# A change to a kernel

A Trainium2 kernel in raw Bass. Each change is traced through the code before it is run; then its result is given, and at the end why.

## The inputs

From the reference program:

~~~python
kernel_name = 'mk_gps_d1_gnn_r8_83e2a5'
~~~

The reference program's inputs, by name, type and shape:

~~~text
x: float32 [12500, 256]
src: int32 [200000]
dst: int32 [200000]
edge_weight: float32 [200000]
L0_gnn_weight: float32 [256, 256]
L0_mix_Wq: float32 [256, 256]
L0_mix_bq: float32 [256]
L0_mix_Wk: float32 [256, 256]
L0_mix_bk: float32 [256]
L0_mix_Wv: float32 [256, 256]
L0_mix_bv: float32 [256]
L0_mix_Wo: float32 [256, 256]
L0_mix_bo: float32 [256]
L0_mix_W1: float32 [256, 1024]
L0_mix_b1: float32 [1024]
L0_mix_W2: float32 [1024, 256]
L0_mix_b2: float32 [256]
L0_mix_ln1_g: float32 [256]
L0_mix_ln1_b: float32 [256]
L0_mix_ln2_g: float32 [256]
L0_mix_ln2_b: float32 [256]
L0_ffn_sW1: float32 [256, 256]
L0_ffn_sb1: float32 [256]
L0_ffn_sW2: float32 [256, 128]
L0_ffn_sb2: float32 [128]
L0_ffn_sW3: float32 [128, 256]
L0_ffn_sb3: float32 [256]
L0_ffn_eW1: float32 [4, 256, 128]
L0_ffn_eb1: float32 [4, 128]
L0_ffn_eW2: float32 [4, 128, 64]
L0_ffn_eb2: float32 [4, 64]
L0_ffn_eW3: float32 [4, 64, 256]
L0_ffn_eb3: float32 [4, 256]
L0_ffn_gW: float32 [256, 4]
L0_ffn_gb: float32 [4]
~~~

## The kernel

This version passes the check below. Parts that the changes do not touch are left out, as marked.

~~~python
from contextlib import ExitStack
import concourse.bass as bass
from concourse import mybir
ALU = mybir.AluOpType
ACT = mybir.ActivationFunctionType
AX = mybir.AxisListType
F32, BF16, I32 = mybir.dt.float32, mybir.dt.bfloat16, mybir.dt.int32
N, D, E = 12500, 256, 200000
T = 125
NT = N // T
P = 128
H2 = D // P
HEADS, DH = 8, 32
HPH = P // DH
FF = 1024
FC = FF // P
NE, EH2 = 4, 64
LN_EPS = 1e-5
KVW = P + HPH
COLS = E // T
RB, ST = 10, 4
SUPER = RB * ST
SUPERS = COLS // SUPER
BLOCKS = COLS // RB
CAP = 36
RW = 2
ROW = CAP * RW
MARK = 256.0
LOW = 7
CH = 18
ENDS = (4, 9, 13, 18)
SPAN = 10
SLOTS = CH * P
REGION = SLOTS + 64
RECORDS = NT * REGION
ZEROS = REGION * RW // 4
TURN_A = 5
TURNS_A = NT // TURN_A
PER_TURN = 2 * ST
SPREAD = (2, 2, 2, 1, 1)
A_FRONT, A_STEPS = 25, 25
STEPS, LATE_STEPS = 48, 70
# ... lines 43 to 45 left out
    def __init__(self, engine, sem, base=0):
        self.engine, self.sem, self.base, self.n = engine, sem, base, 0
    def issue(self, instruction):
        self.n += 1
        instruction.then_inc(self.sem, 1)
    def settle(self):
        self.engine.wait_ge(self.sem, self.base + self.n)
    def then(self, instruction):
        self.issue(instruction)
        self.settle()
def build(nc, x, src, dst, edge_weight, Wg, Wq, bq, Wk, bk, Wv, bv, Wo, bo, W1, b1, W2, b2, g1, be1, g2, be2,
          sW1, sb1, sW2, sb2, sW3, sb3, eW1, eb1, eW2, eb2, eW3, eb3, gW, gb, out):
    ctx = ExitStack()
    with ctx:
        def sb(name, shape, dt=F32):
            return ctx.enter_context(nc.sbuf_tensor(name, shape, dt))
        def sem(name):
            return ctx.enter_context(nc.semaphore(name))
        def sems(name, n):
            return [sem(f"{name}{i}") for i in range(n)]
        banks = [ctx.enter_context(nc.psum_tensor(f"bank{i}", [P, 512], F32)) for i in range(8)]
        support_d = nc.dram_tensor("support_rows", [N, D], F32, kind="Internal").ap()
        xn_d = nc.dram_tensor("xn_rows", [N, D], F32, kind="Internal").ap()
        mix_d = nc.dram_tensor("mixed_rows", [N, D], F32, kind="Internal").ap()
        q_d = nc.dram_tensor("q_phi", [NT, P, H2 * T], F32, kind="Internal").ap()
        table_d = nc.dram_tensor("edge_table", [RECORDS, RW], F32, kind="Internal").ap()
# ... lines 72 to 89 left out
        iota_n = sb("iota_n", [P, T])
# ... lines 91 to 93 left out
        before = sb("before", [T, T], BF16)
# ... lines 95 to 102 left out
        WORK = 54 * 1024 // 4
        GENERAL = 30 * 256
# ... lines 105 to 152 left out
        equal = carve([P, CH, T], F32, acc_flat_p)
        recs = [carve([P, CH, RW], F32, acc_flat_p) for _ in range(2)]
        pair_i, rel_i = (carve([P, CH], I32, acc_flat_p) for _ in range(2))
        gidx = [carve([P, CH], I32, acc_flat_p) for _ in range(2)]
        rel_f = [carve([P, CH], F32, acc_flat_p) for _ in range(2)]
# ... lines 158 to 172 left out
        logit, soft, chosen, rank4 = (carve([T, NE]) for _ in range(4))
# ... lines 174 to 202 left out
        kvb_made, fold_ps, v_step = sem("kvb_made"), sem("fold_ps"), sem("v_step")
        recs_in, landed, q_in, xr_in, xo_in = (sems("recs_in", 2), sems("landed", 8), sems("q_in", 2), sems("xr_in", 2),
                                               sems("xo_in", 2))
        mix_stored, out_stored = sems("mix_stored", 2), sems("out_stored", 2)
        at_ps, at_made, atT_ps, atT_made, wo_ps, r1_made, x1_made, rows_ps_T, x1T_made, h_ps, h_made, ff_ps, r2_made = (
            sem(n) for n in ("at_ps", "at_made", "atT_ps", "atT_made", "wo_ps", "r1_made", "x1_made", "rows_ps_T",
                             "x1T_made", "h_ps", "h_made", "ff_ps", "r2_made"))
        acc_made, gidx_made, eq_made, onehot_made, chunk_ps, agg_read = (sem(n) for n in (
            "acc_made", "gidx_made", "eq_made", "onehot_made", "chunk_ps", "agg_read"))
        yn_made, yT_made, s1_ps, e1_ps, l1_made, l2_ps, s2_made, l2_made, l3_ps, l3_read, gate_read, res_made = (
            sem(n) for n in ("yn_made", "yT_made", "s1_ps", "e1_ps", "l1_made", "l2_ps", "s2_made", "l2_made", "l3_ps",
                             "l3_read", "gate_read", "res_made"))
        logits_made, gexp_go, gexp_made = sem("logits_made"), sem("gexp_go"), sem("gexp_made")
# ... lines 216 to 232 left out
        MAGIC = 12582912.0
        with nc.Block() as block:
            @block.sync
            def _(sp):
                for a, d in ((src_i, src), (dst_i, dst), (wgt, edge_weight)):
                    sp.dma_start(a, d.rearrange("(p c) -> p c", p=T)).then_inc(edges_in, 16)
                for a, d in blocks + broadcasts:
                    sp.dma_start(a, d).then_inc(loads, 16)
                with nc.allow_non_contiguous_dma(reason="bias columns, once"):
                    for a, d in columns:
                        sp.dma_start(a, d).then_inc(loads, 16)
                for s, n in ((rank_read[0], 1), (rank_read[1], 1), (kphi_made, 1), (qphi_made, 1), (sup_read, 1),
                             (kv_read, 1), (kv_added, 1), (sup_stored[0], 16), (sup_stored[1], 16), (q_stored[0], 16),
                             (q_stored[1], 16), (place_made, 1), (row_made, 1), (late_step, 1), (wide_read, 1)):
                    sp.sem_inc(s, n)
                for j in range(TURN_A):
                    sp.sem_inc(xn_stored[j], 16)
                sp.wait_ge(loads, 16 * n_loads)
# ... lines 251 to 290 left out
            def _(dve):
                s = Steps(dve, dve_step)
                dve.wait_ge(made, 4)
                s.issue(dve.tensor_copy(iota_b[:, :], iota_i[:, 0:NT]))
                s.issue(dve.tensor_copy(row_i[0], region_i))
                s.issue(dve.memset(most, 0.0))
                dve.wait_ge(edges_in, 48)
                s.then(dve.tensor_scalar(grp, src_i, -float(T // 2), 1.0 / T, ALU.add, ALU.mult))
                s.then(dve.tensor_scalar(grp, grp, MAGIC, None, ALU.add))
                s.then(dve.tensor_scalar(grp, grp, -MAGIC, None, ALU.add))
                s.issue(dve.tensor_copy(grp_b, grp))
                s.then(dve.scalar_tensor_tensor(rel, grp, -float(T), src_i, ALU.mult, ALU.add))
                s.issue(dve.scalar_tensor_tensor(rec[:, :, 0], dst_i, float(1 << LOW), rel, ALU.mult, ALU.add))
                s.then(dve.tensor_copy(rec[:, :, 1], wgt))
# ... lines 305 to 319 left out
            def _(sp):
                def turn(a, u, packs=True, last=False):
                    i = 2 * a + u
                    for j in range(TURN_A):
                        t = TURN_A * i + j
                        sp.wait_ge(xn_made, t + 1)
                        sp.dma_start(xn_d[bass.ds(t * T, T), :], xn[j]).then_inc(xn_stored[j], 16)
                        if not last:
                            sp.dma_start(xt[j], x[bass.ds((t + TURN_A) * T, T), :]).then_inc(x_in[j], 16)
                    for j in range(TURN_A):
                        t, v = TURN_A * i + j, (TURN_A * u + j) % 2
                        sp.wait_ge(sup_read, t + 2)
                        sp.dma_start(support_d[bass.ds(t * T, T), :], sup[v]).then_inc(sup_stored[v], 16)
                        sp.wait_ge(qphi_made, t + 2)
                        sp.dma_start(q_d[bass.ds(t, 1)].rearrange("t p c -> (t p) c"), qphi[v]).then_inc(q_stored[v], 16)
                for j in range(TURN_A):
                    sp.dma_start(xt[j], x[j * T:(j + 1) * T, :]).then_inc(x_in[j], 16)
                first_pass(sp, turn)
                for v in range(2):
                    sp.wait_ge(sup_stored[v], 16 * (NT // 2) + 16)
                    sp.wait_ge(q_stored[v], 16 * (NT // 2) + 16)
                for j in range(TURN_A):
                    sp.wait_ge(xn_stored[j], 16 * TURNS_A + 16)
            @block.gpsimd
            def _(pool):
                with pool.Fori(0, BLOCKS // PER_TURN) as i:
                    for q in range(PER_TURN):
                        m = PER_TURN * i + q
                        pool.wait_ge(scattered, 16 * m + 16)
                        pool.wait_ge(staged, m + 1)
                        pool.wait_ge(row_made, m + 1)
                        pool.sem_inc(pool_go, 1)
                        pool.indirect_dma_start(table_d, bass.IndirectOffsetOnAxis(row_i[q][:, 0:1], 0),
                                                stage[q % 4][:, 0:ROW], None).then_inc(scattered, 16)
                pool.wait_ge(scattered, 16 * BLOCKS + 16)
# ... lines 355 to 634 left out
                        q = slice(h * DH, (h + 1) * DH)
                        dve.tensor_copy(kvb[q, f, q], kv_sum[f][q, q]).then_inc(kvb_made, 1)
                        dve.tensor_copy(kvb[q, f, P + h:P + h + 1], kv_sum[f][q, P:P + 1]).then_inc(kvb_made, 1)
        FIRST, LAST = -4, NT + 2
        LOOP = range(2, NT - 4)
        steps_done = [0]
        def real(t):
            return not isinstance(t, int) or 0 <= t < NT
        def need(engine, semaphore, value):
            if not (isinstance(value, int) and value <= 0):
                engine.wait_ge(semaphore, value)
        def pipeline(engine, step):
            for k in range(FIRST, LOOP.start):
                step(k, k // 2, k % 2)
            with engine.Fori(LOOP.start // 2, LOOP.stop // 2) as i:
                for h in range(2):
                    step(2 * i + h, i, h)
            for k in range(LOOP.stop, LAST):
                step(k, k // 2, k % 2)
        agg = [banks[h][0:T, 0:D] for h in range(2)]
        ff_ps_rows, xT_cols, yT_cols = banks[2][0:T, 0:D], banks[2][:, 0:H2 * T], banks[2][:, H2 * T:2 * H2 * T]
        wo_rows, shared_ps = banks[5][0:T, 0:D], banks[5][0:T, 0:D]
        s1_cols, s2_cols, e_cols = banks[5][:, 0:H2 * T], banks[5][:, 0:T], banks[6]
        expert_ps = [banks[6 + e // 2][0:T, e % 2 * D:(e % 2 + 1) * D] for e in range(NE)]
# ... lines 659 to 661 left out
        rstd = [root3[:, c:c + 1] for c in range(3)]
        def store_result(sp, t, h, count):
            sp.wait_ge(res_made, count)
            sp.dma_start(out[bass.ds(t * T, T), :], res[h]).then_inc(out_stored[h], 16)
        def first_shared(pe, n):
            for m in range(H2):
                for f in range(H2):
                    mm = pe.matmul(s1_cols[:, m * T:(m + 1) * T], sw1[:, f, m * P:(m + 1) * P],
                                   yT[:, f * T:(f + 1) * T], start=f == 0, stop=f == H2 - 1)
            mm.then_inc(s1_ps, 1)
            for f in range(H2):
                mm = pe.matmul(logits_rows, yT[:, f * T:(f + 1) * T], gw[:, f, :], start=f == 0, stop=f == H2 - 1)
            mm.then_inc(logits_made, 1)
        def first_experts(pe, n):
            for e in range(NE):
                for f in range(H2):
                    mm = pe.matmul(e_cols[:, e * T:(e + 1) * T], ew1[:, f, e, :], yT[:, f * T:(f + 1) * T],
                                   start=f == 0, stop=f == H2 - 1)
            mm.then_inc(e1_ps, 1)
        def second_layers(pe, n):
            pe.wait_ge(l1_made, n + 1)
            for m in range(H2):
                pe.matmul(s2_cols, sw2[:, m, :], s1T[:, m, :], start=m == 0, stop=m == H2 - 1)
            for e in range(NE):
                mm = pe.matmul(e_cols[0:EH2, e * T:(e + 1) * T], ew2[:, e, :], e1T[:, e, :], start=True, stop=True)
            mm.then_inc(l2_ps, 1)
        def third_layers(pe, n):
            pe.wait_ge(l2_made, n + 1)
            pe.matmul(shared_ps, s2T, sw3[:, :], start=True, stop=True)
            for e in range(NE):
                mm = pe.matmul(expert_ps[e], e2T[:, e, :], ew3[:, e, :], start=True, stop=True)
            mm.then_inc(l3_ps, 1)
        def first_hidden(act, n):
            act.wait_ge(s1_ps, n + 1)
            for m in range(H2):
                act.activation(s1T[:, m, :], s1_cols[:, m * T:(m + 1) * T], ACT.Relu, bias=sb1c[:, m:m + 1])
            act.wait_ge(e1_ps, n + 1)
            for e in range(NE):
                mm = act.activation(e1T[:, e, :], e_cols[:, e * T:(e + 1) * T], ACT.Relu, bias=eb1c[:, e:e + 1])
            mm.then_inc(l1_made, 1)
        def second_hidden(act, n):
            act.wait_ge(l2_ps, n + 1)
            need(act, l3_ps, n)
            act.activation(s2T, s2_cols, ACT.Relu, bias=sb2c[:, 0:1]).then_inc(s2_made, 1)
            for e in range(NE):
                mm = act.activation(e2T[0:EH2, e, :], e_cols[0:EH2, e * T:(e + 1) * T], ACT.Relu, bias=eb2c[:, e:e + 1])
            mm.then_inc(l2_made, 1)
        def gate_exp(act, count):
            act.wait_ge(gexp_go, count)
            act.activation(soft, soft, ACT.Exp).then_inc(gexp_made, 1)
        def row_stats(s, dve, c, source):
            s.then(dve.bn_stats(stats3[:, c, :], source))
            dve.sem_inc(gate, 1)
            s.issue(dve.bn_aggr(mean_var3[:, c, :], stats3[:, c, :]))
        def roots(s, dve, between):
            s.settle()
            s.then(dve.tensor_scalar(var3, mean_var3[:, :, 1], LN_EPS, None, ALU.add))
            s.then(dve.tensor_scalar(t3.bitcast(I32), var3.bitcast(I32), 1, None, ALU.logical_shift_right))
            s.issue(dve.tensor_scalar(root3.bitcast(I32), t3.bitcast(I32), -1.0, float(0x5F3759DF), ALU.mult, ALU.add))
            for step, three in enumerate((3.0, 12.0, 768.0)):
                if between:
                    between[step]()
                s.settle()
                s.then(dve.tensor_tensor(t3, root3, root3, ALU.mult))
                s.then(dve.tensor_tensor(t3, t3, var3, ALU.mult))
                s.issue(dve.scalar_tensor_tensor(root3, t3, -three, root3, ALU.add, ALU.mult))
            s.settle()
            s.then(dve.tensor_scalar(root3, root3, -1.0 / 8192.0, None, ALU.mult))
        def normal_rows(s, dve, n, h):
            dve.tensor_scalar(yn, xs[h], mv_mean[2], rstd[2], ALU.subtract, ALU.mult).then_inc(yn_made, 1)
        def largest(s, dve):
            s.issue(dve.tensor_reduce(gstat[:, 0:1], logit, AX.X, ALU.max))
        def ask_exp(s, dve):
            s.settle()
            dve.tensor_scalar(soft, logit, gstat[:, 0:1], None, ALU.subtract).then_inc(gexp_go, 1)
        def total_exp(s, dve, count):
            dve.wait_ge(gexp_made, count)
            s.settle()
            s.then(dve.tensor_reduce(gstat[:, 1:2], soft, AX.X, ALU.add))
            s.issue(dve.reciprocal(gstat[:, 2:3], gstat[:, 1:2]))
        mine = logit.unsqueeze(2).to_broadcast([T, NE, NE])
        others = logit.unsqueeze(1).to_broadcast([T, NE, NE])
        def route_first(s, dve, n):
            dve.wait_ge(logits_made, n + 1)
            dve.tensor_tensor(logit, logits_rows, gbr[:, :], ALU.add).then_inc(gate_read, 1)
            dve.wait_ge(gate_read, n + 1)
            largest(s, dve)
            ask_exp(s, dve)
        def route_gates(s, dve, n):
            total_exp(s, dve, 2 * n + 1)
            s.settle()
            s.then(dve.tensor_scalar(logit, soft, gstat[:, 2:3], None, ALU.mult))
            largest(s, dve)
            ask_exp(s, dve)
        def route_ranks(s, dve):
            s.issue(dve.tensor_tensor(beats, others, mine, ALU.is_gt))
            s.then(dve.tensor_tensor(ties, others, mine, ALU.is_equal))
            s.then(dve.tensor_tensor(ties, ties, tiebreak[:, :, :], ALU.mult))
            s.then(dve.tensor_tensor(beats, beats, ties, ALU.add))
            s.then(dve.tensor_reduce(rank4, beats, AX.X, ALU.add))
            s.issue(dve.tensor_scalar(chosen, rank4, 1.5, None, ALU.is_lt))
        def route_weights(s, dve, n, h):
            dve.wait_ge(gexp_made, 2 * n + 2)
            s.settle()
            s.then(dve.tensor_tensor(soft, soft, chosen, ALU.mult))
            total_exp(s, dve, 2 * n + 2)
            s.settle()
            s.issue(dve.tensor_scalar(gwt[h], soft, gstat[:, 2:3], None, ALU.mult))
        def combine(s, dve, n, h, use):
            dve.wait_ge(l3_ps, n + 1)
            need(dve, out_stored[h], use)
            s.settle()
            s.issue(dve.tensor_tensor(res[h], shared_ps, xs[h], ALU.add))
            for e in range(NE):
                s.settle()
                s.issue(dve.scalar_tensor_tensor(res[h], expert_ps[e], gwt[h][:, e:e + 1], res[h], ALU.mult, ALU.add))
            s.settle()
            dve.sem_inc(l3_read, 1)
            dve.sem_inc(res_made, 1)
        with nc.Block() as block:
            @block.sync
            def _(sp):
                regions = table_d.rearrange("(t n) w -> t n w", n=REGION)
                def step(k, i, h):
                    if real(k + 2):
                        need(sp, onehot_made, CH * (k + 1))
                        sp.dma_start(recs[h].rearrange("p c w -> p (c w)"),
                                     regions[bass.ds(k + 2, 1), 0:SLOTS, :].rearrange("t (p c) w -> (t p) (c w)", c=CH)
                                     ).then_inc(recs_in[h], 16)
                    if real(k + 4):
                        need(sp, at_ps, k + 3)
                        sp.dma_start(qT[h], q_d[bass.ds(k + 4, 1)].rearrange("t p c -> (t p) c")).then_inc(q_in[h], 16)
                    if real(k + 2):
                        need(sp, r1_made, k + 1)
                        sp.dma_start(xr[h], xn_d[bass.ds((k + 2) * T, T), :]).then_inc(xr_in[h], 16)
                    if real(k + 1):
                        need(sp, acc_made, k)
                        sp.dma_start(xo[1 - h], x[bass.ds((k + 1) * T, T), :]).then_inc(xo_in[1 - h], 16)
                    if real(k):
                        sp.wait_ge(acc_made, k + 1)
                        sp.dma_start(mix_d[bass.ds(k * T, T), :], mixed[h]).then_inc(mix_stored[h], 16)
                    if real(k - 2):
                        store_result(sp, k - 2, h, k - 1)
                pipeline(sp, step)
                for h in range(2):
                    sp.wait_ge(mix_stored[h], 16 * (NT // 2))
                    sp.wait_ge(out_stored[h], 16 * (NT // 2))
            @block.gpsimd
            def _(pool):
                def gathers(g, i, h):
                    for q in range(4):
                        if q == 0:
                            pool.wait_ge(gidx_made, g + 1)
                        need(pool, chunk_ps, CH * (g - 2) + ENDS[q] if not isinstance(g, int) or g > 1 else 0)
                        pool.sem_inc(pool_go, 1)
                        for c in range(ENDS[q - 1] if q else 0, ENDS[q]):
                            pool.indirect_dma_start(rowbuf[h][c], None, support_d,
                                                    bass.IndirectOffsetOnAxis(gidx[h][:, c:c + 1], 0)
                                                    ).then_inc(landed[4 * h + q], 16)
                for g in range(2):
                    gathers(g, 0, g)
                with pool.Fori(1, NT // 2) as i:
                    for h in range(2):
                        gathers(2 * i + h, i, h)
            @block.tensor
            def _(pe):
                def sum_chunks(k, i, h, chunks):
                    if not real(k):
                        return
                    for c in chunks:
                        q = sum(c >= end for end in ENDS)
                        if c == 0 or c in ENDS:
                            size = ENDS[q] - (ENDS[q - 1] if q else 0)
                            pe.wait_ge(landed[4 * h + q], 16 * size * i + 16 * size)
                        if c == 0:
                            need(pe, agg_read, k - 1)
                        pe.wait_ge(onehot_made, CH * k + c + 1)
                        pe.matmul(agg[h], onehot[h][c], rowbuf[h][c], start=c == 0, stop=c == CH - 1).then_inc(chunk_ps, 1)
                def turn_rows(k):
                    if real(k + 1):
                        pe.wait_ge(x1_made, k + 2)
                    if real(k - 1):
                        pe.wait_ge(yn_made, k)
                    if real(k):
                        pe.wait_ge(r2_made, k + 1)
                    if real(k + 1):
                        for f in range(H2):
                            mm = pe.transpose(xT_cols[:, f * T:(f + 1) * T], x1[:, f * P:(f + 1) * P], ident[0:T, 0:T])
                    if real(k - 1):
                        for f in range(H2):
                            mm = pe.transpose(yT_cols[:, f * T:(f + 1) * T], yn[:, f * P:(f + 1) * P], ident[0:T, 0:T])
                    if real(k + 1) or real(k - 1):
                        mm.then_inc(rows_ps_T, 1)
                def widen(t):
                    pe.wait_ge(x1T_made, t + 1)
                    need(pe, h_made, t)
                    for m in range(FC):
                        for f in range(H2):
                            mm = pe.matmul(banks[3 + m // 4][:, m % 4 * T:(m % 4 + 1) * T], w1[:, f, m * P:(m + 1) * P],
                                           x1T[:, f * T:(f + 1) * T], start=f == 0, stop=f == H2 - 1)
                        if m % 4 == 3:
                            mm.then_inc(h_ps, 1)
                def narrow(t):
                    pe.wait_ge(h_made, t + 1)
                    need(pe, yT_made, t - 1)
                    for m in range(FC):
                        mm = pe.matmul(ff_ps_rows, hT[:, m, :], w2[:, m, :], start=m == 0, stop=m == FC - 1)
                    mm.then_inc(ff_ps, 1)
# ... lines 870 to 875 left out
                def turn_attention(t):
                    pe.wait_ge(at_made, t + 1)
                    for f in range(H2):
                        mm = pe.transpose(atT_cols[:, f * T:(f + 1) * T], at[:, f * P:(f + 1) * P], ident[0:T, 0:T])
                    mm.then_inc(atT_ps, 1)
                def project(t):
                    pe.wait_ge(atT_made, t + 1)
                    for f in range(H2):
                        mm = pe.matmul(wo_rows, atT[:, f * T:(f + 1) * T], wo[:, f, :], start=f == 0, stop=f == H2 - 1)
                    mm.then_inc(wo_ps, 1)
                def step(k, i, h):
                    sum_chunks(k, i, h, range(0, 6))
                    if real(k + 1):
                        pe.wait_ge(r1_made, k + 2)
                    if real(k + 2):
                        pe.wait_ge(at_made, k + 3)
                    if real(k - 2):
                        third_layers(pe, k - 2)
                    turn_rows(k)
                    sum_chunks(k, i, h, range(6, 8))
                    if real(k + 1):
                        widen(k + 1)
                    if real(k - 1):
                        pe.wait_ge(yT_made, k)
                        need(pe, l3_read, k - 1)
                        first_shared(pe, k - 1)
                        first_experts(pe, k - 1)
                    if real(k + 1):
                        narrow(k + 1)
                    if real(k + 2):
                        if real(k - 1):
                            pe.wait_ge(gate_read, k)
                        turn_attention(k + 2)
                    sum_chunks(k, i, h, range(8, 11))
                    if real(k - 1):
                        second_layers(pe, k - 1)
                    sum_chunks(k, i, h, range(11, 14))
                    if real(k + 2):
                        need(pe, s2_made, k)
                        project(k + 2)
                    if real(k + 3):
                        if real(k + 2):
                            pe.wait_ge(atT_made, k + 3)
                        attend(k + 3, (k + 3) // 2 if isinstance(k, int) else i + 1 + h, 1 - h)
                    sum_chunks(k, i, h, range(14, CH))
# ... lines 921 to 923 left out
            def _(act):
                def scale(k, h, chunks):
                    if not real(k + 1):
                        return
                    for c in chunks:
                        if c == 0:
                            act.wait_ge(eq_made, k + 2)
                            need(act, chunk_ps, CH * k)
                        act.activation(onehot[1 - h][c], equal[:, c, :], ACT.Copy,
                                       scale=recs[1 - h][:, c, 1:2]).then_inc(onehot_made, 1)
                def hidden(t, half):
                    act.wait_ge(h_ps, 2 * t + half + 1)
                    if half == 0:
                        need(act, ff_ps, t)
                    for m in range(half * FC // 2, (half + 1) * FC // 2):
                        mm = act.activation(hT[:, m, :], banks[3 + half][:, m % 4 * T:(m % 4 + 1) * T], ACT.Relu,
                                            bias=b1c[:, m:m + 1])
                    if half:
                        mm.then_inc(h_made, 1)
                def step(k, i, h):
                    if real(k + 1) or real(k - 1):
                        act.wait_ge(rows_ps_T, k + 2)
                    if real(k + 1):
                        act.copy(x1T, xT_cols).then_inc(x1T_made, 1)
                    if real(k - 1):
                        act.copy(yT, yT_cols).then_inc(yT_made, 1)
                    if real(k + 1):
                        hidden(k + 1, 0)
                        hidden(k + 1, 1)
                    if real(k - 1):
                        first_hidden(act, k - 1)
                        gate_exp(act, 2 * (k - 1) + 1)
                    scale(k, h, range(0, 9))
                    if real(k + 2):
                        act.wait_ge(atT_ps, k + 3)
                        act.copy(atT, atT_cols).then_inc(atT_made, 1)
                    scale(k, h, range(9, 14))
                    if real(k - 1):
                        second_hidden(act, k - 1)
                        gate_exp(act, 2 * (k - 1) + 2)
                    scale(k, h, range(14, CH))
                pipeline(act, step)
            @block.vector
            def _(dve):
                def decode(s, k, h):
                    i = k // 2 if isinstance(k, int) else None
                    def record():
                        s.issue(dve.tensor_scalar(pair_i, recs[h][:, :, 0], float((N << LOW) - 1), None, ALU.min))
                    def fields():
                        s.issue(dve.tensor_scalar(rel_i, pair_i, (1 << LOW) - 1, None, ALU.bitwise_and))
                        dve.tensor_scalar(gidx[h], pair_i, LOW, None, ALU.logical_shift_right).then_inc(gidx_made, 1)
                    def place_in_tile():
                        s.issue(dve.tensor_copy(rel_f[h], rel_i))
                    return record, fields, place_in_tile
                def edge_sums(s, k, h):
                    dve.wait_ge(chunk_ps, CH * k + CH)
                    dve.wait_ge(acc_made, k + 1)
                    dve.tensor_tensor(xs[h], agg[h], mixed[h], ALU.add).then_inc(agg_read, 1)
                    dve.wait_ge(agg_read, k + 1)
                    row_stats(s, dve, 2, xs[h])
# ... lines 984 to 993 left out
                    mm.then_inc(at_made, 1)
                def step(s, k, i, h):
                    n0 = s.n
                    if real(k - 1):
                        edge_sums(s, k - 1, 1 - h)
                    more = real(k + 1)
                    if more:
                        nxt = (k + 1) // 2 if isinstance(k, int) else i + h
                        dve.wait_ge(recs_in[1 - h], 16 * nxt + 16)
                        need(dve, landed[4 * (1 - h) + 3], 16 * (CH - ENDS[2]) * nxt)
                    roots(s, dve, decode(s, k + 1, 1 - h) if more else None)
                    if more:
                        s.then(dve.scalar_tensor_tensor(r1, r1, mv_mean[0], rows["g1r"][:, :], ALU.subtract, ALU.mult))
                        dve.scalar_tensor_tensor(x1, r1, rstd[0], rows["be1r"][:, :], ALU.mult, ALU.add).then_inc(x1_made, 1)
                    if real(k - 1):
                        need(dve, rows_ps_T, k + 1)
                        normal_rows(s, dve, k - 1, 1 - h)
                    if real(k - 2):
                        combine(s, dve, k - 2, h, 16 * ((k - 2) // 2) if isinstance(k, int) else 16 * i - 16)
                    if real(k):
                        s.then(dve.scalar_tensor_tensor(r2, r2, mv_mean[1], rows["g2r"][:, :], ALU.subtract, ALU.mult))
                        need(dve, mix_stored[h], 16 * i)
                        dve.scalar_tensor_tensor(mixed[h], r2, rstd[1], xo[h], ALU.mult, ALU.add).then_inc(acc_made, 1)
                    if more:
                        need(dve, onehot_made, CH * (k + 1))
                        dve.tensor_tensor(equal, iota_n[:, :].unsqueeze(1).to_broadcast([P, CH, T]),
                                          rel_f[1 - h].unsqueeze(2).to_broadcast([P, CH, T]), ALU.is_equal
                                          ).then_inc(eq_made, 1)
                    if real(k + 2):
                        dve.wait_ge(xr_in[h], 16 * i + 32)
                        s.issue(dve.tensor_tensor(xr[h], xr[h], rows["bor"][:, :], ALU.add))
                    if more:
                        dve.wait_ge(xo_in[1 - h], 16 * nxt + 16)
                        s.issue(dve.tensor_tensor(xo[1 - h], xo[1 - h], rows["be2r"][:, :], ALU.add))
                    if real(k - 1):
                        route_first(s, dve, k - 1)
                        route_gates(s, dve, k - 1)
                        route_ranks(s, dve)
                    if more:
                        dve.wait_ge(ff_ps, k + 2)
                        dve.wait_ge(x1_made, k + 2)
                        need(dve, acc_made, k + 1)
                        dve.tensor_tensor(r2, ff_ps_rows, x1, ALU.add).then_inc(r2_made, 1)
                        dve.wait_ge(r2_made, k + 2)
                        row_stats(s, dve, 1, r2)
                    if real(k - 1):
                        route_weights(s, dve, k - 1, 1 - h)
                    if real(k + 2):
                        dve.wait_ge(wo_ps, k + 3)
                        s.settle()
                        dve.tensor_tensor(r1, wo_rows, xr[h], ALU.add).then_inc(r1_made, 1)
                        dve.wait_ge(r1_made, k + 3)
                        row_stats(s, dve, 0, r1)
                    if real(k + 3):
                        normalise_attention(s, k + 3)
                    return s.n - n0
                front = Steps(dve, v_step)
                front.issue(dve.memset(e2T[EH2:EH2 + 1, :, :], 1.0))
                front.issue(dve.memset(mean_var3, 1.0))
                front.issue(dve.tensor_tensor(rows["be1r"][:, :], rows["be1r"][:, :], rows["b2r"][:, :], ALU.add))
                front.then(dve.tensor_tensor(ew3[EH2:EH2 + 1, :, :], ew3[EH2:EH2 + 1, :, :],
                                             sb3x[EH2:EH2 + 1, :].unsqueeze(1).to_broadcast([1, NE, D]), ALU.add))
                for k in range(FIRST, LOOP.start):
# ... lines 1057 to 1066 left out
        with nc.Block() as block:
            @block.sync
            def _(sp):
                with sp.If(sp.value_load(late_i[0:1, 0:1], min_val=0, max_val=1) > 0):
                    for a, d in ((all_src, src), (all_dst, dst), (all_w, edge_weight)):
                        sp.dma_start(a, d.rearrange("(p c) -> p c", p=T)).then_inc(all_in, 16)
                    sp.dma_start(acc[:, :, :], mix_d.rearrange("(t p) d -> p t d", p=T)).then_inc(all_in, 16)
                    with sp.Fori(0, NT // 2) as i:
                        for h in range(2):
                            store_result(sp, 2 * i + h, h, NT + 2 * i + h + 1)
                    for h in range(2):
                        sp.wait_ge(out_stored[h], 16 * NT)
            @block.gpsimd
            def _(pool):
                with pool.If(pool.value_load(late_i[0:1, 0:1], min_val=0, max_val=1) > 0):
                    pool.iota(wide, pattern=[[1, SPAN * T]], base=0, channel_multiplier=0,
                              allow_small_or_imprecise_dtypes=True).then_inc(wide_made, 1)
                    pool.iota(span_o, pattern=[[SPAN * T, NT // SPAN]], base=0, channel_multiplier=0,
                              allow_small_or_imprecise_dtypes=True).then_inc(wide_made, 1)
                    with pool.Fori(0, COLS) as c:
                        pool.wait_ge(edge_made, c + 1)
                        pool.sem_inc(pool_go, 1)
                        pool.indirect_dma_start(edge_row, None, support_d, bass.IndirectOffsetOnAxis(edge_i[:, 0:1], 0)
                                                ).then_inc(edge_in, 16)
            @block.tensor
            def _(pe):
                with pe.If(pe.value_load(late_i[0:1, 0:1], min_val=0, max_val=1) > 0):
                    with pe.Fori(0, COLS) as c:
                        pe.wait_ge(edge_in, 16 * c + 16)
                        for k in range(NT // SPAN):
                            pe.wait_ge(wide_hot_made, NT // SPAN * c + k + 1)
                            pe.wait_ge(wide_read, NT // SPAN * c + k + 1)
                            for b in range(SPAN):
                                mm = pe.matmul(banks[b // 2][0:T, b % 2 * D:(b % 2 + 1) * D],
                                               wide_hot[:, b * T:(b + 1) * T], edge_row, start=True, stop=True)
                            mm.then_inc(wide_ps, 1)
                    with pe.Fori(NT, 2 * NT) as n:
                        pe.wait_ge(yn_made, n + 1)
                        for f in range(H2):
                            mm = pe.transpose(yT_cols[:, f * T:(f + 1) * T], yn[:, f * P:(f + 1) * P], ident[0:T, 0:T])
                        mm.then_inc(rows_ps_T, 1)
                        pe.wait_ge(yT_made, n + 1)
                        pe.wait_ge(l3_read, n)
                        first_shared(pe, n)
                        first_experts(pe, n)
                        pe.wait_ge(gate_read, n + 1)
                        second_layers(pe, n)
                        third_layers(pe, n)
            @block.scalar
            def _(act):
                with act.If(act.value_load(late_i[0:1, 0:1], min_val=0, max_val=1) > 0):
                    with act.Fori(NT, 2 * NT) as n:
                        act.wait_ge(rows_ps_T, n + 3)
                        act.copy(yT, yT_cols).then_inc(yT_made, 1)
                        first_hidden(act, n)
                        gate_exp(act, 2 * n + 1)
                        second_hidden(act, n)
                        gate_exp(act, 2 * n + 2)
            @block.vector
            def _(dve):
                with dve.If(dve.value_load(late_i[0:1, 0:1], min_val=0, max_val=1) > 0):
# ... lines 1128 to 1148 left out
                    with dve.Fori(0, NT // 2) as i:
                        s = Steps(dve, v_step, steps_done[0] + LATE_STEPS * i)
                        for h in range(2):
                            t = 2 * i + h
                            n = NT + t
                            dve.tensor_copy(xs[h], acc_flat[:, bass.ds(t * D, D)]).then_inc(agg_read, 1)
                            dve.wait_ge(agg_read, n + 1)
                            row_stats(s, dve, 2, xs[h])
                            roots(s, dve, None)
                            dve.wait_ge(rows_ps_T, n + 2)
                            normal_rows(s, dve, n, h)
                            route_first(s, dve, n)
                            route_gates(s, dve, n)
# ... lines 1162 to 1165 left out
_INS = ["x", "src", "dst", "edge_weight", "L0_gnn_weight", "L0_mix_Wq", "L0_mix_bq", "L0_mix_Wk", "L0_mix_bk",
# ... lines 1167 to 1170 left out
_OUTS = [((N, D), "float32")]
def kernel(**inputs):
# ... lines 1173 to 1178 left out
    for name in _INS:
        a = _np.ascontiguousarray(inputs[name])
        arrays[f"in_{name}_dram"] = a
        args.append(nc.dram_tensor(f"in_{name}_dram", a.shape, _mybir.dt.from_np(a.dtype), kind="ExternalInput").ap())
    for i, (shape, dtype) in enumerate(_OUTS):
        dt = _mybir.dt.from_np(_np.dtype(dtype))
        args.append(nc.dram_tensor(f"out_{i}_dram", shape, dt, kind="ExternalOutput").ap())
# ... lines 1186 to 1189 left out
~~~

## The check

Each version is built for the chip and then run in the instruction-level simulator with its race detector on. The run must end, and the outputs must be finite and agree with the reference within bounds. A version can fail by a data race, a semaphore race, a deadlock, NaN or inf, wrong values, a read of memory that it has not written, or a refusal by the build. The simulator fills memory that was never written with NaN and refuses most reads of bytes that still belong to an earlier tile.

## Change 1, to the kernel above

~~~diff
--- before.py
+++ after.py
@@ -635,8 +635,8 @@
                         q = slice(h * DH, (h + 1) * DH)
                         dve.tensor_copy(kvb[q, f, q], kv_sum[f][q, q]).then_inc(kvb_made, 1)
                         dve.tensor_copy(kvb[q, f, P + h:P + h + 1], kv_sum[f][q, P:P + 1]).then_inc(kvb_made, 1)
-        FIRST, LAST = -4, NT + 2
-        LOOP = range(2, NT - 4)
+        FIRST, LAST = -4, NT + 3
+        LOOP = range(4, NT - 4)
         steps_done = [0]
         def real(t):
             return not isinstance(t, int) or 0 <= t < NT
@@ -652,6 +652,7 @@
             for k in range(LOOP.stop, LAST):
                 step(k, k // 2, k % 2)
         agg = [banks[h][0:T, 0:D] for h in range(2)]
+        iota_ps = banks[0][:, D:D + T]
         ff_ps_rows, xT_cols, yT_cols = banks[2][0:T, 0:D], banks[2][:, 0:H2 * T], banks[2][:, H2 * T:2 * H2 * T]
         wo_rows, shared_ps = banks[5][0:T, 0:D], banks[5][0:T, 0:D]
         s1_cols, s2_cols, e_cols = banks[5][:, 0:H2 * T], banks[5][:, 0:T], banks[6]
@@ -691,14 +692,19 @@
             for e in range(NE):
                 mm = pe.matmul(expert_ps[e], e2T[:, e, :], ew3[:, e, :], start=True, stop=True)
             mm.then_inc(l3_ps, 1)
+        def gate_exp(act, count):
+            act.wait_ge(gexp_go, count)
+            act.activation(soft, soft, ACT.Exp).then_inc(gexp_made, 1)
         def first_hidden(act, n):
             act.wait_ge(s1_ps, n + 1)
             for m in range(H2):
                 act.activation(s1T[:, m, :], s1_cols[:, m * T:(m + 1) * T], ACT.Relu, bias=sb1c[:, m:m + 1])
+            gate_exp(act, 2 * n + 1)
             act.wait_ge(e1_ps, n + 1)
             for e in range(NE):
                 mm = act.activation(e1T[:, e, :], e_cols[:, e * T:(e + 1) * T], ACT.Relu, bias=eb1c[:, e:e + 1])
             mm.then_inc(l1_made, 1)
+            gate_exp(act, 2 * n + 2)
         def second_hidden(act, n):
             act.wait_ge(l2_ps, n + 1)
             need(act, l3_ps, n)
@@ -706,21 +712,16 @@
             for e in range(NE):
                 mm = act.activation(e2T[0:EH2, e, :], e_cols[0:EH2, e * T:(e + 1) * T], ACT.Relu, bias=eb2c[:, e:e + 1])
             mm.then_inc(l2_made, 1)
-        def gate_exp(act, count):
-            act.wait_ge(gexp_go, count)
-            act.activation(soft, soft, ACT.Exp).then_inc(gexp_made, 1)
         def row_stats(s, dve, c, source):
             s.then(dve.bn_stats(stats3[:, c, :], source))
             dve.sem_inc(gate, 1)
             s.issue(dve.bn_aggr(mean_var3[:, c, :], stats3[:, c, :]))
-        def roots(s, dve, between):
+        def roots(s, dve):
             s.settle()
             s.then(dve.tensor_scalar(var3, mean_var3[:, :, 1], LN_EPS, None, ALU.add))
             s.then(dve.tensor_scalar(t3.bitcast(I32), var3.bitcast(I32), 1, None, ALU.logical_shift_right))
             s.issue(dve.tensor_scalar(root3.bitcast(I32), t3.bitcast(I32), -1.0, float(0x5F3759DF), ALU.mult, ALU.add))
-            for step, three in enumerate((3.0, 12.0, 768.0)):
-                if between:
-                    between[step]()
+            for three in (3.0, 12.0, 768.0):
                 s.settle()
                 s.then(dve.tensor_tensor(t3, root3, root3, ALU.mult))
                 s.then(dve.tensor_tensor(t3, t3, var3, ALU.mult))
@@ -800,8 +801,8 @@
                     if real(k):
                         sp.wait_ge(acc_made, k + 1)
                         sp.dma_start(mix_d[bass.ds(k * T, T), :], mixed[h]).then_inc(mix_stored[h], 16)
-                    if real(k - 2):
-                        store_result(sp, k - 2, h, k - 1)
+                    if real(k - 3):
+                        store_result(sp, k - 3, 1 - h, k - 2)
                 pipeline(sp, step)
                 for h in range(2):
                     sp.wait_ge(mix_stored[h], 16 * (NT // 2))
@@ -840,17 +841,17 @@
                 def turn_rows(k):
                     if real(k + 1):
                         pe.wait_ge(x1_made, k + 2)
-                    if real(k - 1):
-                        pe.wait_ge(yn_made, k)
+                    if real(k - 2):
+                        pe.wait_ge(yn_made, k - 1)
                     if real(k):
                         pe.wait_ge(r2_made, k + 1)
                     if real(k + 1):
                         for f in range(H2):
                             mm = pe.transpose(xT_cols[:, f * T:(f + 1) * T], x1[:, f * P:(f + 1) * P], ident[0:T, 0:T])
-                    if real(k - 1):
+                    if real(k - 2):
                         for f in range(H2):
                             mm = pe.transpose(yT_cols[:, f * T:(f + 1) * T], yn[:, f * P:(f + 1) * P], ident[0:T, 0:T])
-                    if real(k + 1) or real(k - 1):
+                    if real(k + 1) or real(k - 2):
                         mm.then_inc(rows_ps_T, 1)
                 def widen(t):
                     pe.wait_ge(x1T_made, t + 1)
@@ -863,7 +864,7 @@
                             mm.then_inc(h_ps, 1)
                 def narrow(t):
                     pe.wait_ge(h_made, t + 1)
-                    need(pe, yT_made, t - 1)
+                    need(pe, yT_made, t - 2)
                     for m in range(FC):
                         mm = pe.matmul(ff_ps_rows, hT[:, m, :], w2[:, m, :], start=m == 0, stop=m == FC - 1)
                     mm.then_inc(ff_ps, 1)
@@ -889,29 +890,29 @@
                         pe.wait_ge(r1_made, k + 2)
                     if real(k + 2):
                         pe.wait_ge(at_made, k + 3)
-                    if real(k - 2):
-                        third_layers(pe, k - 2)
+                    if real(k - 3):
+                        third_layers(pe, k - 3)
                     turn_rows(k)
                     sum_chunks(k, i, h, range(6, 8))
                     if real(k + 1):
                         widen(k + 1)
-                    if real(k - 1):
-                        pe.wait_ge(yT_made, k)
-                        need(pe, l3_read, k - 1)
-                        first_shared(pe, k - 1)
-                        first_experts(pe, k - 1)
+                    if real(k - 2):
+                        pe.wait_ge(yT_made, k - 1)
+                        need(pe, l3_read, k - 2)
+                        first_shared(pe, k - 2)
+                        first_experts(pe, k - 2)
                     if real(k + 1):
                         narrow(k + 1)
                     if real(k + 2):
-                        if real(k - 1):
-                            pe.wait_ge(gate_read, k)
+                        if real(k - 2):
+                            pe.wait_ge(gate_read, k - 1)
                         turn_attention(k + 2)
                     sum_chunks(k, i, h, range(8, 11))
-                    if real(k - 1):
-                        second_layers(pe, k - 1)
+                    if real(k - 2):
+                        second_layers(pe, k - 2)
                     sum_chunks(k, i, h, range(11, 14))
                     if real(k + 2):
-                        need(pe, s2_made, k)
+                        need(pe, s2_made, k - 1)
                         project(k + 2)
                     if real(k + 3):
                         if real(k + 2):
@@ -941,40 +942,36 @@
                     if half:
                         mm.then_inc(h_made, 1)
                 def step(k, i, h):
-                    if real(k + 1) or real(k - 1):
+                    if real(k + 1) or real(k - 2):
                         act.wait_ge(rows_ps_T, k + 2)
                     if real(k + 1):
                         act.copy(x1T, xT_cols).then_inc(x1T_made, 1)
-                    if real(k - 1):
+                    if real(k - 2):
                         act.copy(yT, yT_cols).then_inc(yT_made, 1)
                     if real(k + 1):
                         hidden(k + 1, 0)
                         hidden(k + 1, 1)
-                    if real(k - 1):
-                        first_hidden(act, k - 1)
-                        gate_exp(act, 2 * (k - 1) + 1)
+                    if real(k - 2):
+                        first_hidden(act, k - 2)
                     scale(k, h, range(0, 9))
                     if real(k + 2):
                         act.wait_ge(atT_ps, k + 3)
                         act.copy(atT, atT_cols).then_inc(atT_made, 1)
                     scale(k, h, range(9, 14))
-                    if real(k - 1):
-                        second_hidden(act, k - 1)
-                        gate_exp(act, 2 * (k - 1) + 2)
+                    if real(k - 2):
+                        second_hidden(act, k - 2)
                     scale(k, h, range(14, CH))
                 pipeline(act, step)
             @block.vector
             def _(dve):
-                def decode(s, k, h):
-                    i = k // 2 if isinstance(k, int) else None
-                    def record():
-                        s.issue(dve.tensor_scalar(pair_i, recs[h][:, :, 0], float((N << LOW) - 1), None, ALU.min))
-                    def fields():
-                        s.issue(dve.tensor_scalar(rel_i, pair_i, (1 << LOW) - 1, None, ALU.bitwise_and))
-                        dve.tensor_scalar(gidx[h], pair_i, LOW, None, ALU.logical_shift_right).then_inc(gidx_made, 1)
-                    def place_in_tile():
-                        s.issue(dve.tensor_copy(rel_f[h], rel_i))
-                    return record, fields, place_in_tile
+                def decode(s, t, n, h):
+                    dve.wait_ge(recs_in[h], 16 * n + 16)
+                    need(dve, landed[4 * h + 3], 16 * (CH - ENDS[2]) * n)
+                    s.then(dve.tensor_scalar(pair_i, recs[h][:, :, 0], float((N << LOW) - 1), None, ALU.min))
+                    dve.tensor_scalar(gidx[h], pair_i, LOW, None, ALU.logical_shift_right).then_inc(gidx_made, 1)
+                    s.then(dve.tensor_scalar(rel_i, pair_i, (1 << LOW) - 1, None, ALU.bitwise_and))
+                    need(dve, eq_made, t - 1)
+                    s.issue(dve.tensor_copy(rel_f[h], rel_i))
                 def edge_sums(s, k, h):
                     dve.wait_ge(chunk_ps, CH * k + CH)
                     dve.wait_ge(acc_made, k + 1)
@@ -994,41 +991,42 @@
                     mm.then_inc(at_made, 1)
                 def step(s, k, i, h):
                     n0 = s.n
-                    if real(k - 1):
-                        edge_sums(s, k - 1, 1 - h)
                     more = real(k + 1)
-                    if more:
-                        nxt = (k + 1) // 2 if isinstance(k, int) else i + h
-                        dve.wait_ge(recs_in[1 - h], 16 * nxt + 16)
-                        need(dve, landed[4 * (1 - h) + 3], 16 * (CH - ENDS[2]) * nxt)
-                    roots(s, dve, decode(s, k + 1, 1 - h) if more else None)
+                    nxt = (k + 1) // 2 if isinstance(k, int) else i + h
+                    roots(s, dve)
                     if more:
                         s.then(dve.scalar_tensor_tensor(r1, r1, mv_mean[0], rows["g1r"][:, :], ALU.subtract, ALU.mult))
                         dve.scalar_tensor_tensor(x1, r1, rstd[0], rows["be1r"][:, :], ALU.mult, ALU.add).then_inc(x1_made, 1)
+                    if real(k - 2):
+                        need(dve, rows_ps_T, k + 1)
+                        normal_rows(s, dve, k - 2, h)
+                    if real(k - 3):
+                        combine(s, dve, k - 3, 1 - h, 16 * ((k - 3) // 2) if isinstance(k, int) else 16 * (i + h) - 32)
                     if real(k - 1):
-                        need(dve, rows_ps_T, k + 1)
-                        normal_rows(s, dve, k - 1, 1 - h)
-                    if real(k - 2):
-                        combine(s, dve, k - 2, h, 16 * ((k - 2) // 2) if isinstance(k, int) else 16 * i - 16)
+                        edge_sums(s, k - 1, 1 - h)
                     if real(k):
                         s.then(dve.scalar_tensor_tensor(r2, r2, mv_mean[1], rows["g2r"][:, :], ALU.subtract, ALU.mult))
                         need(dve, mix_stored[h], 16 * i)
                         dve.scalar_tensor_tensor(mixed[h], r2, rstd[1], xo[h], ALU.mult, ALU.add).then_inc(acc_made, 1)
                     if more:
                         need(dve, onehot_made, CH * (k + 1))
-                        dve.tensor_tensor(equal, iota_n[:, :].unsqueeze(1).to_broadcast([P, CH, T]),
+                        s.settle()
+                        dve.tensor_tensor(equal, iota_ps.unsqueeze(1).to_broadcast([P, CH, T]),
                                           rel_f[1 - h].unsqueeze(2).to_broadcast([P, CH, T]), ALU.is_equal
                                           ).then_inc(eq_made, 1)
+                    if real(k + 2):
+                        decode(s, k + 2, i + 1, h)
                     if real(k + 2):
                         dve.wait_ge(xr_in[h], 16 * i + 32)
                         s.issue(dve.tensor_tensor(xr[h], xr[h], rows["bor"][:, :], ALU.add))
                     if more:
                         dve.wait_ge(xo_in[1 - h], 16 * nxt + 16)
                         s.issue(dve.tensor_tensor(xo[1 - h], xo[1 - h], rows["be2r"][:, :], ALU.add))
-                    if real(k - 1):
-                        route_first(s, dve, k - 1)
-                        route_gates(s, dve, k - 1)
+                    if real(k - 2):
+                        route_first(s, dve, k - 2)
+                        route_gates(s, dve, k - 2)
                         route_ranks(s, dve)
+                        route_weights(s, dve, k - 2, h)
                     if more:
                         dve.wait_ge(ff_ps, k + 2)
                         dve.wait_ge(x1_made, k + 2)
@@ -1036,8 +1034,6 @@
                         dve.tensor_tensor(r2, ff_ps_rows, x1, ALU.add).then_inc(r2_made, 1)
                         dve.wait_ge(r2_made, k + 2)
                         row_stats(s, dve, 1, r2)
-                    if real(k - 1):
-                        route_weights(s, dve, k - 1, 1 - h)
                     if real(k + 2):
                         dve.wait_ge(wo_ps, k + 3)
                         s.settle()
@@ -1050,6 +1046,7 @@
                 front = Steps(dve, v_step)
                 front.issue(dve.memset(e2T[EH2:EH2 + 1, :, :], 1.0))
                 front.issue(dve.memset(mean_var3, 1.0))
+                front.issue(dve.tensor_copy(iota_ps, iota_n[:, :]))
                 front.issue(dve.tensor_tensor(rows["be1r"][:, :], rows["be1r"][:, :], rows["b2r"][:, :], ALU.add))
                 front.then(dve.tensor_tensor(ew3[EH2:EH2 + 1, :, :], ew3[EH2:EH2 + 1, :, :],
                                              sb3x[EH2:EH2 + 1, :].unsqueeze(1).to_broadcast([1, NE, D]), ALU.add))
@@ -1119,9 +1116,7 @@
                         act.wait_ge(rows_ps_T, n + 3)
                         act.copy(yT, yT_cols).then_inc(yT_made, 1)
                         first_hidden(act, n)
-                        gate_exp(act, 2 * n + 1)
                         second_hidden(act, n)
-                        gate_exp(act, 2 * n + 2)
             @block.vector
             def _(dve):
                 with dve.If(dve.value_load(late_i[0:1, 0:1], min_val=0, max_val=1) > 0):
@@ -1154,7 +1149,7 @@
                             dve.tensor_copy(xs[h], acc_flat[:, bass.ds(t * D, D)]).then_inc(agg_read, 1)
                             dve.wait_ge(agg_read, n + 1)
                             row_stats(s, dve, 2, xs[h])
-                            roots(s, dve, None)
+                            roots(s, dve)
                             dve.wait_ge(rows_ps_T, n + 2)
                             normal_rows(s, dve, n, h)
                             route_first(s, dve, n)
~~~

### Trace

1. Hunks in order.
- `FIRST, LAST` becomes -4, NT+3. `LOOP` starts at 4.
- `iota_ps = banks[0][:, D:D + T]` is new: 128 partitions, fp32 columns 256 to 380 of PSUM bank 0.
- `gate_exp` moves into `first_hidden`, both calls (gexp_go, gexp_made, soft).
- `roots` loses `between`.
- sync stores tile k-3, slot 1-h (res_made, out_stored).
- PE: yT transposes, shared and expert layers go from k-1 to k-2, and third layers to k-3 (yn_made, yT_made, l3_read, gate_read, s2_made, banks 2, 5, 6, 7).
- ACT gets the same shift.
- DVE: `decode` is for tile k+2 (recs_in, landed, gidx, rel_f, eq_made). `edge_sums` comes after `combine`, `equal` reads `iota_ps`, and route_weights follows route_ranks.
- front copies `iota_n` to `iota_ps`.
- The late block drops its own `gate_exp` and the argument of `roots`.

2. Step counts. Old decode issued record, rel_i and rel_f through `s`: 3. New decode issues pair_i, rel_i and rel_f: 3, with gidx outside `s` both times. `roots` itself is unchanged, and the routing calls only move. The steady count keeps matching STEPS 48, and the late count LATE_STEPS 70. Lines 1057 to 1066 are left out.

3. Slots and counts of the shifted stages. Combine(k-3, 1-h): for k=4, h=0, i=2 the use is 16*2-32=0, and (4-3)//2=0. For k=5 it is 16*3-32=16, and 16*(2//2)=16. For k=NT+2 the last tile NT-1 is combined and stored, with `res_made` count k-2=NT. Closed.

4. Could the moved exp deadlock? ACT step k, in `first_hidden`, waits `gexp_go` 2(k-2)+1, which DVE step k raises in route_first. Before it DVE waits, among others:
- `l3_ps` k-2: PE third_layers early in step k, needing l2_made from ACT step k-1;
- `chunk_ps` 18k: PE step k-1;
- `onehot_made` 18(k+1): ACT step k-1;
- `recs_in` for k+2 and `xr_in`, `xo_in`: sync step k, behind counts of step k-1;
- `logits_made` k-1: PE first_shared(k-2), after yT_made k-1, which ACT gives before `hidden`.

The second exp needs `gexp_go` 2n+2, from route_gates after the first exp. `l1_made` is raised before it, so PE proceeds. PE `turn_attention` needs gate_read k-1, raised by route_first. No cycle. At k=2 (n=0) the needs are 1 and 2 in the same order.

5. Does decode(k+2) overwrite live data? recs[h]: sync refills after onehot_made 18(k+1), so tile k is scaled. rel_f[h]: the reader was `equal` of tile k in step k-1, which `need(dve, eq_made, t - 1)`, with t-1=k+1, closes. The read of rel_f[1-h] in step k follows a new `s.settle()`. At k=-2, n=0 and recs_in 16 is met by the first load.

6. gidx[h]: gathers of tile k read it, and the only wait is `landed[4 * h + 3]`, quarter 3. The old order had edge_sums first, whose chunk_ps covered all quarters of the tile that used that slot; now quarters 0 to 2 of tile k are covered only through Pool issue order. The Trainium skill's DMA page says DMAs through the same engine are not ordered in completion, while Q7 cores compute SWDGE descriptors. If the offsets are read at descriptor generation, the later landing implies the earlier reads; otherwise this may race. Left as possible.

7. xs, gwt and statistics. edge_sums(k-1) writes xs[1-h] after combine(k-3, 1-h) read it and settled. normal_rows(k-2, h) reads xs[h] and mean_var3[:, 2], set in step k-1, and its rewrite comes after combine's settled instructions or the agg_read wait. gwt[h] from route_weights(k-2, h) is read by combine in step k+1 as slot 1-h', which is h. Closed.

8. iota_ps content. Written in `front` from `iota_n` (SBUF, all 128 partitions), fp32, by DVE: legal. `equal` has one PSUM input and one SBUF input: legal. agg[0] is `banks[0][0:T, 0:D]`, columns 0 to 255, so bytes do not overlap. `start=True` clears only bits in the bank, not data. The first read at k=-1 follows `front.then` and more settles. Values stay right.

9. iota_ps timing. In bank 0 PE writes agg[0] for even tiles, and DVE now also reads iota_ps in every step with `more`. The Trainium skill's PSUM page says two engines on the same bank and quadrant at once collide even at disjoint columns, and no hardware arbitrates. What separates them? Take k=4, h=0. PE step 4 runs 18 matmuls `pe.matmul(agg[h], onehot[h][c], rowbuf[h][c], ...)` into bank 0, each waiting for landed, agg_read 3 and onehot_made 72+c+1. DVE step 4 reads iota_ps after `need(dve, onehot_made, CH * (k + 1))`, 90, i.e. all 18 onehots of tile 4 exist. That releases PE's last matmuls and DVE's read together.

10. Does another DVE wait before that read close it? edge_sums(3) waits chunk_ps 72, only tiles 0 to 3. combine(1) waits l3_ps 2, raised after chunks 0 to 5 of tile 4. Nothing requires chunk_ps 90. In the other direction, PE waits agg_read 3 and for r1_made, at_made and x1_made, all raised before `equal` in step 4. PE chunks 8 to 17 lie behind gate_read k-1=3, which route_first raises after `equal`; so those follow the read. Chunks 6 and 7 have, besides the r1_made and at_made waits, third_layers(1) and turn_rows (x1_made 6, yn_made 3, r2_made 5) before them, all met before `equal`. So chunks 6 and 7 of tile 4 may run beside `equal`, in the same bank and quadrants 0 to 3.

11. Correction to step 9: the last matmuls are held by gate_read; the unordered pair is the earlier chunks, up to 7. chunks 0 to 5 precede third_layers(1), hence l3_ps 2, which combine awaited; they are ordered. For tile 0, k=0: neither real(k-2) nor real(k-3) holds, so all 18 matmuls into bank 0 lack both the l3_ps order and the gate_read wait, and DVE `equal` at k=0 waits, besides its own `s.settle()`, only onehot_made 18. They are unordered with `equal` for chunks before the next PE wait on a later DVE event: at least chunks 0 to 7, since narrow(1) is followed by turn_attention(2), which has only at_made 3. This is the first meeting.

12. The late block. rows_ps_T now totals NT+3 after the main pipeline (k=-1..NT+1), where it was NT+2. ACT's `wait_ge(rows_ps_T, n + 3)` at n=NT is then already met before the first late transpose, and yT_cols is read unordered. It matters only if late_i is 1, which the printed lines do not decide.

13. Ranking. The bank 0 conflict between agg[0] matmuls and the `equal` read is met first, at tile 0, and returns on even tiles. The gidx rewrite is possible, and the late count conditional. The forecast is a data race of the PSUM bank kind.

Verdict before the run: it fails with a data race (chance of passing: 20 in 100).

### Result

The version failed with a data race.

~~~text
PsumBankConflict: PSUM bank conflict (core 0): DVE READ(bank0) and the earlier PE WRITE(bank0) both use PSUM bank 0, partitions 0-31, and nothing orders them: the earlier instruction is PE instruction #3828 and engine DVE is only synchronized with PE instructions through #3818.
Prior Instruction I-6462 :  PE Matmult wait:S[onehot_made]>=8 out=[dt.float32@bank0_set:[[512, 125], [1, 256]]] in=[dt.float32@acc_set+1792:[[25600, 128], [1, 256]], dt.float32@acc_set+10091:[[25600, 128], [1, 125]]] start_tensor_calc=False stop_tensor_calc=False tile_size=(128, 128) tile_position=(0, 0)  update:S[chunk_ps]++1
Current Instruction I-8498 : DVE TensorTensor wait:S[v_step]>=94 out=[dt.float32@acc_set+13716:[[25600, 128], [1, 2250]]] in=[dt.float32@bank0_set+256:[[512, 128], [0, 18], [1, 125]], dt.float32@acc_set+16128:[[25600, 128], [1, 18], [0, 125]]] op=AluOpType.is_equal  update:S[eq_made]++1
~~~

## Trying a fix

Step 11 found it: Matmult #3828, waiting `onehot_made>=8`, is chunk 7 of tile 0; DVE, synchronized through #3818, reads `iota_ps` in bank 0 at k=0. `equal` needs a copy in the idle bank `1 - h`. Steps 6 and 12 name possibly unordered `gidx` reads and late counts, mended too.

~~~diff
--- before.py
+++ after.py
@@ -653,5 +653,5 @@
                 step(k, k // 2, k % 2)
         agg = [banks[h][0:T, 0:D] for h in range(2)]
-        iota_ps = banks[0][:, D:D + T]
+        iota_ps = [banks[h][:, D:D + T] for h in range(2)]
         ff_ps_rows, xT_cols, yT_cols = banks[2][0:T, 0:D], banks[2][:, 0:H2 * T], banks[2][:, H2 * T:2 * H2 * T]
         wo_rows, shared_ps = banks[5][0:T, 0:D], banks[5][0:T, 0:D]
@@ -967,5 +967,7 @@
                 def decode(s, t, n, h):
                     dve.wait_ge(recs_in[h], 16 * n + 16)
-                    need(dve, landed[4 * h + 3], 16 * (CH - ENDS[2]) * n)
+                    for q in range(4):
+                        size = ENDS[q] - (ENDS[q - 1] if q else 0)
+                        need(dve, landed[4 * h + q], 16 * size * n)
                     s.then(dve.tensor_scalar(pair_i, recs[h][:, :, 0], float((N << LOW) - 1), None, ALU.min))
                     dve.tensor_scalar(gidx[h], pair_i, LOW, None, ALU.logical_shift_right).then_inc(gidx_made, 1)
@@ -1012,5 +1014,5 @@
                         need(dve, onehot_made, CH * (k + 1))
                         s.settle()
-                        dve.tensor_tensor(equal, iota_ps.unsqueeze(1).to_broadcast([P, CH, T]),
+                        dve.tensor_tensor(equal, iota_ps[1 - h].unsqueeze(1).to_broadcast([P, CH, T]),
                                           rel_f[1 - h].unsqueeze(2).to_broadcast([P, CH, T]), ALU.is_equal
                                           ).then_inc(eq_made, 1)
@@ -1047,5 +1049,6 @@
                 front.issue(dve.memset(e2T[EH2:EH2 + 1, :, :], 1.0))
                 front.issue(dve.memset(mean_var3, 1.0))
-                front.issue(dve.tensor_copy(iota_ps, iota_n[:, :]))
+                for h in range(2):
+                    front.issue(dve.tensor_copy(iota_ps[h], iota_n[:, :]))
                 front.issue(dve.tensor_tensor(rows["be1r"][:, :], rows["be1r"][:, :], rows["b2r"][:, :], ALU.add))
                 front.then(dve.tensor_tensor(ew3[EH2:EH2 + 1, :, :], ew3[EH2:EH2 + 1, :, :],
@@ -1114,5 +1117,5 @@
                 with act.If(act.value_load(late_i[0:1, 0:1], min_val=0, max_val=1) > 0):
                     with act.Fori(NT, 2 * NT) as n:
-                        act.wait_ge(rows_ps_T, n + 3)
+                        act.wait_ge(rows_ps_T, n + 4)
                         act.copy(yT, yT_cols).then_inc(yT_made, 1)
                         first_hidden(act, n)
@@ -1151,5 +1154,5 @@
                             row_stats(s, dve, 2, xs[h])
                             roots(s, dve)
-                            dve.wait_ge(rows_ps_T, n + 2)
+                            dve.wait_ge(rows_ps_T, n + 3)
                             normal_rows(s, dve, n, h)
                             route_first(s, dve, n)
~~~

In step k, PE writes bank `h`. Bank `1 - h` was finished for tile k-1 before `edge_sums` passed, and tile k+1 enters it only after `eq_made` and its onehots, so both directions are ordered. The added `landed` waits precede `gidx_made`, hence no cycle. Risks: another user of bank 1 columns in left-out lines, the front step count growing by one, and a hidden fault in the shifted stages. A pass looks more likely than not. Chance of passing: 77 in 100.

The patched version passed the check.

The run confirms that the patched version passes; it was not run on a chip. The two-bank iota cures the bank fault and keeps the PSUM read, at the cost of spare columns of bank 1 and one more front copy. That the `landed` waits precede `gidx_made` does not by itself exclude a cycle. There is none because in step k they await the gathers of tile k, which need only `gidx_made` k+1, raised in step k-2, and `chunk_ps` counts of tile k-2, which PE reaches without this decode. The `landed` waits and late counts were not tested alone. From k=3 on, the waits on quarters 0 and 1 repeat order that `combine` already gives through `l3_ps`.

## Why change 1 failed

By the Trainium skill's PSUM page, two engines in one bank and quadrant at once collide even at disjoint columns, and colliding reads mostly return wrong data, so on a chip the read of `iota_ps` could give wrong values, with the error `PSUM_COLLISION`. Before the change `equal` read `iota_n` from SBUF and touched no bank, so it needed no order against the `agg` matmuls.

The trace in hindsight. The forecast was right. Step 11 decided it, with tile 0 and chunks 0 to 7.

Step 9 is false in "each waiting for landed, agg_read 3": `landed` is awaited only at c = 0, 4, 9 and 13, and `agg_read` only at c = 0. Its "releases PE's last matmuls" was rightly corrected in step 11.

Step 12 holds: the count is NT+3 and ACT waited n+3. It missed DVE's stale `n + 2`. The patched version has `n + 4` and `n + 3`. Whether that branch executes is not printed, so the pass alone does not prove those two hunks.

Step 6 is too wide in "the only wait" and in "quarters 0 to 2". From k=3 on, `combine` waits `l3_ps` k-2 before `decode`, and PE raises it after chunks 0 to 5 of tile k, whose `landed` waits cover quarters 0 and 1. Only quarter 2 then rested on Pool issue order, and all of 0 to 2 did only for k=0 to 2. The patched version waits for all four quarters before it rewrites `gidx`, which closes that doubt; no run showed it to be a fault. Step 2 rests partly on left-out lines.

To carry over. When a constant moves into spare columns of a PSUM bank that PE accumulates into, check by bank and quadrant that every access to it by another engine is ordered against every matmul there, in the first tiles too, where the `real(...)` guards drop waits.
